# A change to a kernel

A Trainium2 kernel in raw Bass. Each change is traced through the code before it is run; then its result is given, and at the end why.

## The inputs

From the reference program:

~~~python
kernel_name = 'mk_seq_preln_d1_jaxref_r8_72e79f'
~~~

The reference program's inputs, by name, type and shape:

~~~text
L0_attn_x: float32 [2, 1024, 128]
L0_attn_W_attn: float32 [128, 384]
L0_attn_b_attn: float32 [384]
L0_attn_W_proj: float32 [128, 128]
L0_attn_b_proj: float32 [128]
L0_ffn_Wg: float32 [8, 128]
L0_ffn_W1: float32 [8, 512, 128]
L0_ffn_b1: float32 [8, 512]
L0_ffn_Wo: float32 [128, 256]
L0_ffn_bo: float32 [128]
~~~

## The kernel

This version passes the check below. Parts that the changes do not touch are left out, as marked.

~~~python
import concourse.bass as bass
from concourse import mybir
from contextlib import ExitStack
F32 = mybir.dt.float32
F32R = mybir.dt.float32r
U32 = mybir.dt.uint32
ALU = mybir.AluOpType
ACT = mybir.ActivationFunctionType
AX = mybir.AxisListType
P = 128
B, T, C = 2, 1024, 128
H, DH = 16, 8
WIN, POOLED, LEVELS = 64, 8, 4
NB = T // WIN
GH = 4
NG = H // GH
UNITS = B * NG
LK = LEVELS * POOLED
GK = GH * (LK - POOLED)
TT = T // P
SLOTS = 3
HR = GH * DH
VC = HR + GH
SR = SLOTS * HR
E, HID = 8, 256
TOPK = 2
LN_EPS, GATE_EPS = 1e-5, 1e-9
QSCALE = 1.0 / float(DH) ** 0.5
PAD = WIN
C_IDENT = 0
C_BAND = C_IDENT + P
C_POOLM = C_BAND + WIN
POOLC = sum(P // (POOLED << l) for l in range(LEVELS))
C_VMASK = C_POOLM + POOLC
C_DEN = C_VMASK + HR
C_IOTA = C_DEN + GH
C_HEAD = C_IOTA + E
C_BARRED = C_HEAD + GH
C_COLS = C_BARRED + WIN
def shape_constants(np):
    c = np.zeros((P, C_COLS), np.float32)
    c[:, C_IDENT:C_IDENT + P] = np.eye(P)
    key, qry = np.arange(P)[:, None], np.arange(WIN)[None, :]
    c[:, C_BAND:C_BAND + WIN] = np.where((key > qry) & (key <= qry + WIN), np.finfo(np.float32).max, 0.0)
    c[:, C_BARRED:C_BARRED + WIN] = np.where((key > qry) & (key <= qry + WIN), 0.0, -2.0 ** 127)
    weight = POOLED * 2.0 ** ((np.arange(P) % LK) // POOLED)
    at = C_POOLM
    for l in range(LEVELS):
        n = POOLED << l
        for i in range(P // n):
            c[i * n:(i + 1) * n, at] = 1.0 / n
            at += 1
    for j in range(GH):
        c[j * LK:(j + 1) * LK, C_VMASK + j * DH:C_VMASK + (j + 1) * DH] = weight[:LK, None]
        c[j * LK:(j + 1) * LK, C_DEN + j] = weight[:LK]
    c[:, C_IOTA:C_IOTA + E] = np.arange(E)
    for r in range(SR + 2 * GH):
        c[r, C_HEAD + r % GH] = 1.0
    return c
def weights_by_input(np, inputs):
    def paired(w, bias):
        rows = np.array(w, np.float32)
        rows[C - 1] = bias
        last = np.array(np.broadcast_to(w[C - 1], w.shape), np.float32)
        last[C - 1] = 0.0
        return rows, last
    def by_row(w):
        w = np.array(w, np.float32)
        for t in range(2):
            part = w[..., t * C:(t + 1) * C]
            part[...] = part.reshape(part.shape[:-1] + (NG, GH, DH)).swapaxes(-1, -3).reshape(part.shape).copy()
        return w
    wqkv, wqkv_last = paired(by_row(inputs["L0_attn_W_attn"]), by_row(inputs["L0_attn_b_attn"]))
    w1, w1_last = paired(np.asarray(inputs["L0_ffn_W1"]).transpose(2, 0, 1).reshape(C, E * 2 * HID), np.asarray(inputs["L0_ffn_b1"]).reshape(-1))
    wg, wg_last = paired(np.asarray(inputs["L0_ffn_Wg"]).T, 0.0)
    wo = np.asarray(inputs["L0_ffn_Wo"]).T.reshape(2, P, C).transpose(1, 0, 2)
    return {
        "x": inputs["L0_attn_x"], "wqkv": np.stack([wqkv, wqkv_last], 1), "w_proj": inputs["L0_attn_W_proj"], "b_proj": inputs["L0_attn_b_proj"],
        "wg": np.stack([wg, wg_last], 1), "w1": np.stack([w1.reshape(C, E, 2 * HID), w1_last.reshape(C, E, 2 * HID)], 2), "wo": wo,
        "b_o": inputs["L0_ffn_bo"], "shape_constants": shape_constants(np),
    }
GENERAL = {"xT", "pl", "qd", "kd", "k0", "qk", "kp", "v", "pv", "guard", "shiftT", "shiftR", "proj", "x2T", "gatelog", "hidT", "y"}
ACT_LAST = {"v", "hidT", "shiftR"}
ACT_FIRST = {"xT", "qk", "kp", "x2T", "qd", "kd", "k0"}
APART = {"k0"}
LAG = 3
GUARD_AT = [4, 3, 2, 2, 2, 2, 2]
DIRECT = [0, 1, 2, 4]
HEADS_BY_DVE = [("heads", u, j) for u in DIRECT for j in (2, 3)]
SPU = 2 + NB // 2
def schedule():
    s = [("stat", 0, 0), ("stat", 0, 1), ("apply", 0, 0), ("apply", 0, 1), ("xT", 0, 0), ("pl", 0), ("xT", 0, 1)]
    s += [("qd", 0), ("kd", 0), ("qd", 1), *[("heads", 0, j) for j in range(GH)], ("k0", 0), ("k0", 1)]
    s += [("guard", 0, 0), ("guard", 0, 1), ("shift", 0), ("keys lo", 0), ("keys lo", 1), ("qk", 0, 0, 0), ("qk", 0, 0, 1)]
    s += [("shiftR", 0), ("shiftR", 1), ("shift load", 0)]
    unmasked, local, norms = [], [], []
    def mask():
        s.append(("mask",) + unmasked.pop(0))
    def attend():
        u, k = local.pop(0)
        s.append(("out", u, k))
        if k % 4 == 1:
            s.extend(norms)
            norms.clear()
        if k % 4 == 3:
            norms.append(("values", u, k // 4))
        if k == NB // 2 - 1:
            norms.append(("norm", u))
    beside = {
        0: {0: [("v", 0, 0)], 1: [("v", 0, 1), ("kd", 1)], 2: [*[("heads", 1, j) for j in range(GH)], ("pv", 0, 0)], 3: [("pv", 0, 1)],
            4: [("qk", 0, 1, 0)], 5: [("qk", 0, 1, 1), ("pv", 0, 2)], 6: [("kp", 0)], 7: [("pv", 0, 3)]},
        1: {0: [("kd", 2)], 1: [("stat", 1, 0)], 2: [("heads", 2, j) for j in range(GH)], 4: [("stat", 1, 1)], 5: [("apply", 1, 0)],
            7: [("apply", 1, 1)], 8: [("xT", 1, 0)], 9: [("pl", 1)]},
        2: {0: [("xT", 1, 1)], 1: [("kp", 1)], 3: [("qk", 1, 0, 0)], 4: [("qk", 1, 0, 1)], 5: [("kd", 4)], 6: [("qk", 1, 1, 0)],
            7: [("heads", 4, j) for j in range(GH)], 8: [("qk", 1, 1, 1)]},
        3: {0: [("pv", 1, 0)], 1: [("pv", 1, 1)], 3: [("pv", 1, 2)], 5: [("pv", 1, 3)], 7: [("v", 1, 0)], 9: [("v", 1, 1)]},
        5: {0: [("rden", 0)], 6: [("spread", 0, 0)], 7: [("spread", 0, 1), ("proj", 0, 0)], 8: [("proj", 0, 1)], 9: [("stat2", 0, 0)]},
        6: {0: [("stat2", 0, 1)], 1: [("apply2", 0, 0)], 3: [("apply2", 0, 1)], 4: [("x2T", 0, 0)], 8: [("gate weights",), ("x2T", 0, 1)]},
        7: {0: [("gatelog", 0, 0)], 3: [("gatelog", 0, 1)], 4: [("gatelog", 0, 2)], 5: [("gatelog", 0, 3)],
            6: [("gate", 0, 0), ("gate", 0, 1)], 8: [("gate", 0, 2)]},
    }
    for i, (u, at) in enumerate([(4, 6), (4, 8), (5, 6), (5, 8), (6, 5), (6, 7), (7, 0), (7, 1)]):
        beside.setdefault(u, {}).setdefault(at, []).append(("w1", i))
    for u in range(UNITS):
        for i in range(SPU):
            s.append(("score", u, i))
            if unmasked:
                mask()
# ... lines 129 to 149 left out
    beside = {
        (0, 4): [("rden", 1)], (2, 4): [("spread", 1, 0), ("spread", 1, 1)], (3, 1): [("proj", 1, 0)],
        (3, 3): [("stat2", 1, 0)], (3, 5): [("proj", 1, 1)], (4, 2): [("stat2", 1, 1)], (4, 6): [("apply2", 1, 0)],
        (4, 7): [("apply2", 1, 1)], (5, 2): [("x2T", 1, 0)], (5, 4): [("x2T", 1, 1)], (6, 0): [("gatelog", 1, 0)],
        (6, 1): [("gatelog", 1, 1)], (6, 2): [("gatelog", 1, 2), ("gatelog", 1, 3), ("gate", 1, 0), ("gate", 1, 1)],
        (6, 5): [("gate", 1, 2)], (7, 7): [("gate", 1, 3)],
# ... lines 156 to 165 left out
SCHEDULE = schedule()
GEN = [s for s in SCHEDULE if s[0] in GENERAL]
GEN_AT = {s: n for n, s in enumerate(GEN)}
GEN_FIRST = [5, 6, 7, 0, 1, 2, 4, 5, 6, 7, 2, 1, 6, 7]
GEN_BANK = GEN_FIRST + [5 + n % 3 for n in range(len(GEN) - len(GEN_FIRST))]
GEN_PREV = [max([m for m in range(n) if GEN_BANK[m] == GEN_BANK[n]], default=None) for n in range(len(GEN))]
GEN_LAST = {b: max(n for n in range(len(GEN_FIRST)) if GEN_FIRST[n] == b) for b in (0, 1, 2, 4)}
SCORE_BANKS = 3
HID_BANKS = 5
P_RING = 5
SIG_RING, TMP_RING = 3, 5
LAST_BY_PE = 2
LAST_EXPERTS = [(B * TT - 1, e) for e in range(E - LAST_BY_PE, E)]
STAGES = 2
BARRED_BY_PE = (2, 5)
IDLE = {("xT", 0, 0): 22, ("guard", 0, 0): 4, ("score", 0, 0): 2}
IDLE_POOLING = 4
LN_TILES = TT // 2
def build(nc, x_d, wqkv_d, wproj_d, bproj_d, wg_d, w1_d, wo_d, bo_d, const_d, out_d):
    ctx = ExitStack()
    with ctx:
        def sb(name, shape, dt=F32):
            return ctx.enter_context(nc.sbuf_tensor(name, shape, dt))
        def sem(name):
            return ctx.enter_context(nc.semaphore(name))
# ... lines 191 to 196 left out
        denom = sb("denom", [P, T])
        wqkv = sb("wqkv_sb", [P, 2, 3 * C])[:, :, :]
        wqkv_parts = sb("wqkv_parts", [P, 2, 3 * C], F32R)
        wqkv_hi, wqkv_lo = (wqkv_parts[:, n, :] for n in range(2))
        w3_hi = sb("w3_hi", [P, 2, SLOTS, HR], F32R)
        w3_lo = sb("w3_lo", [P, 2, SLOTS, HR], F32R)
        wk3 = sb("wk3", [P, NG - 1, SLOTS, HR])
        w3 = wqkv[:, 0, 0:2 * C].rearrange("p (t r g) -> p t r g", t=2, g=NG)[:, :, :, 0].unsqueeze(2).broadcast_to([P, 2, SLOTS, HR])
        dcomp = sb("dcomp", [P, P])
        stage = denom[WIN:WIN + VC, :]
        q_dram = [nc.dram_tensor(f"q_rows{b}", (SLOTS * P, T), F32).ap() for b in range(B)]
        k_dram = [nc.dram_tensor(f"k_rows{b}", (2 * P, T), F32).ap() for b in range(B)]
        r_dram = [nc.dram_tensor(f"r_rows{b}", (H, T), F32).ap() for b in range(B)]
        p_dram = [nc.dram_tensor(f"p_rows{b}", (SLOTS * P, NB * LK), F32).ap() for b in range(B)]
        wproj = sb("wproj", [P, C])
        bproj_b = sb("bproj_b", [P, C])
        bo_b = sb("bo_b", [P, C])
        xT_hi = sb("xT_hi", [P, PAD + T], F32R)
        xT_lo = sb("xT_lo", [P, PAD + T], F32R)
        xpool = sb("xpool", [P, NB + LEVELS, LEVELS, POOLED])
        arena = sb("arena", [P, 4, T], F32R)
        q_hi, q_lo, k_hi, k_lo = (arena[:, n, :] for n in range(4))
        kpool = sb("kpool", [P, 2, NB * LK], F32R)
        kpool_hi, kpool_lo = kpool[:, 0, :], kpool[:, 1, :]
# ... lines 221 to 228 left out
        pkm = [sb(f"pkm{i}", [P, NB, GH, LK], F32R) for i in range(2)]
# ... lines 230 to 248 left out
        x2T = [(xT_hi, xT_lo), (kst[0], kst[1])]
# ... lines 250 to 261 left out
        hidT = [r.rearrange("p (a q) -> p a q", a=2) for r in ring[SIG_RING + TMP_RING + 2:]]
# ... lines 263 to 270 left out
        bank = [ctx.enter_context(nc.psum_tensor(f"bank{i}", [P, 512], F32)) for i in range(8)]
        def gen_bank(step):
            return bank[GEN_BANK[GEN_AT[step]]]
        x_in = [sem(f"x_in{b}") for b in range(3)]
# ... lines 275 to 281 left out
        wqkv_whole, wqkv_high = sem("wqkv_whole"), sem("wqkv_high")
# ... lines 283 to 286 left out
        gen_full = sem("gen_full")
        gen_hi = sem("gen_hi")
        gen_dve = sem("gen_dve")
# ... lines 290 to 294 left out
        qst_in = [sem(f"qst_in{i}") for i in range(2)]
        kst_in = [sem(f"kst_in{i}") for i in range(2)]
        qmk_in = [sem(f"qmk_in{i}") for i in range(2)]
        pkm_ready = sem("pkm_ready")
        shift_in = [sem(f"shift_in{i}") for i in range(2)]
        shift_heads_in = [sem(f"shift_heads_in{i}") for i in range(2)]
        pkm_in = [sem(f"pkm_in{i}") for i in range(2)]
        q_spilled, k_spilled, p_spilled = ([sem(f"{n}_spilled{b}") for b in range(B)] for n in ("q", "k", "p"))
        value_in = sem("value_in")
        score_full, exp_done, out_done, norm_done, vaug_ready = (sem(n) for n in ("score_full", "exp_done", "out_done", "norm_done", "vaug_ready"))
        spread_done, r_spilled = sem("spread_done"), sem("r_spilled")
        w1_whole, w1_high, w1_ready = sem("w1_whole"), sem("w1_high"), sem("w1_ready")
        wg_ready = sem("wg_ready")
        gsub_ready, gexp_ready = sem("gsub_ready"), sem("gexp_ready")
# ... lines 309 to 311 left out
        def wait_gen_done(eng, step):
            before = GEN[:GEN_AT[step] + 1]
            if step[0] in APART:
                eng.wait_ge(k0_done, sum(s[0] in APART for s in before))
            elif step[0] in ACT_LAST:
                eng.wait_ge(gen_act, sum(s[0] in ACT_LAST for s in before))
            else:
                eng.wait_ge(gen_dve, sum(s[0] not in ACT_LAST and s[0] not in APART for s in before))
        def barred_by_pe(lo):
            return lo % (NB // 2) in BARRED_BY_PE
        def wait_prob(eng, lo):
            if barred_by_pe(lo):
                eng.wait_ge(exp_done, lo // (NB // 2) * SPU + 2 + lo % (NB // 2) + 1)
            else:
                eng.wait_ge(mask_done, sum(not barred_by_pe(k) for k in range(lo + 1)))
        def wait_gen_full(eng, step):
            eng.wait_ge(gen_full, GEN_AT[step] + 1)
        def wait_gen_hi(eng, step):
            eng.wait_ge(gen_hi, sum(s[0] in ACT_FIRST for s in GEN[:GEN_AT[step] + 1]))
        def wait_unit_loads(eng, u, *sems):
            for pair, counts in sems:
                eng.wait_ge(pair[u % 2], 16 * sum(counts[u % 2:u + 1:2]))
        def head_columns(eng, u, j):
            wait_gen_done(eng, ("kd", u))
            if u >= 2:
                eng.wait_ge(score_full, (u - 2) * SPU + 2)
            out = pkm[u % 2][0:SR, :, j, :]
            src = pks[:, :].bitcast(F32).rearrange("p (c k) -> p c k", k=LK)
            mine = const[0:SR, C_HEAD + j:C_HEAD + j + 1]
            if ("heads", u, j) in HEADS_BY_DVE:
                eng.tensor_scalar(out, src, mine, None, ALU.mult).then_inc(pkm_ready, 1)
            else:
                eng.activation(out, src, ACT.Copy, scale=mine).then_inc(pkm_ready, 1)
        QST, KST, QMK = (qst_in, [0, 3, 3, 3, 3, 1, 1, 1]), (kst_in, [0, 3, 3, 3, 2, 2, 2, 2]), (qmk_in, [GH] * UNITS)
        SHIFT, SHIFT_HEADS = (shift_in, [0] + [1] * (UNITS - 1)), (shift_heads_in, [1] * UNITS)
        PKM = (pkm_in, [0 if u in DIRECT else GH for u in range(UNITS)])
        block = ctx.enter_context(nc.Block())
        @block.sync
        def _(sp):
            xv = x_d.rearrange("b (t p) c -> b p t c", p=P)
            sp.dma_start(xres[:, 0:TT // 2, :], xv[0, :, 0:TT // 2, :]).then_inc(x_in[0], 16)
            sp.dma_start(xres[:, TT // 2:TT, :], xv[0, :, TT // 2:TT, :]).then_inc(x_in[1], 16)
# ... lines 354 to 360 left out
            def move(dst, src):
                return sp.dma_start(dst.bitcast(F32), src.bitcast(F32))
            def load_w1(n):
                if n >= STAGES:
                    sp.wait_ge(w1_ready, n - STAGES + 1)
                sp.dma_start(w1_stage[n % STAGES][:, :, :], w1_d[:, n]).then_inc(w1_in[n % STAGES], 16)
            def spill(dst, src, loaded):
                move(dst, src).then_inc(loaded, 16)
            def spill_queries(b):
                wait_gen_done(sp, ("qk", b, 0, 1))
                spill(q_dram[b][0:P, :], q_hi, q_spilled[b])
                spill(q_dram[b][P:SLOTS * P, :].rearrange("(n p) t -> p n t", n=2), arena[:, 0:2, :], q_spilled[b])
            def spill_keys(b):
                wait_gen_done(sp, ("qk", b, 1, 1))
                spill(k_dram[b].rearrange("(n p) t -> p n t", n=2), arena[:, 2:4, :], k_spilled[b])
            def spill_pooled(b):
                wait_gen_done(sp, ("kp", b))
                spill(p_dram[b][2 * P:SLOTS * P, :], kpool_hi, p_spilled[b])
                spill(p_dram[b][0:2 * P, :].rearrange("(n p) t -> p n t", n=2), kpool[:, :, :], p_spilled[b])
            def load_queries(u):
                b, g, s = u // NG, u % NG, u % 2
                if u >= 2:
                    sp.wait_ge(score_full, (u - 2) * SPU + 2)
                    if u < 7:
                        wait_unit_loads(sp, u - 2, QMK)
                if u <= NG:
                    wait_gen_done(sp, ("qk", b, 0, 1))
                    for n, src in enumerate((q_hi, q_hi, q_lo)):
                        move(qst[s][n * HR:(n + 1) * HR, :], src[g:P:NG, :]).then_inc(qst_in[s], 16)
                    return
                sp.wait_ge(q_spilled[b], 32)
                sp.dma_start(qst[s][0:SR, :].bitcast(F32), q_dram[b][g:SLOTS * P:NG, :]).then_inc(qst_in[s], 16)
            def load_pooled(u):
                b, g, s = u // NG, u % NG, u % 2
                sp.wait_ge(p_spilled[b], 32)
                sp.wait_ge(score_full, (u - 2) * SPU + 2)
                for j in range(GH):
                    sp.dma_start(pkm[s][j:SR:GH, :, j, :].bitcast(F32),
                                 p_dram[b][GH * j + g:SLOTS * P:GH * NG, :].rearrange("r (c k) -> r c k", k=LK)).then_inc(pkm_in[s], 16)
            def load_keys(u):
                b, g, s = u // NG, u % NG, u % 2
                if u >= 2:
                    sp.wait_ge(score_full, (u - 1) * SPU)
                if u < NG:
                    wait_gen_done(sp, ("qk", 0, 1, 1))
                    for n, src in enumerate((k_hi, k_lo, k_hi)):
                        move(kst[s][n * HR:(n + 1) * HR, PAD:], src[g:P:NG, :]).then_inc(kst_in[s], 16)
                    return
                sp.wait_ge(k_spilled[b], 16)
                sp.dma_start(kst[s][0:2 * HR, PAD:].bitcast(F32), k_dram[b][g:2 * P:NG, :]).then_inc(kst_in[s], 16)
                sp.dma_start(kst[s][2 * HR:SR, PAD:].bitcast(F32), k_dram[b][g:P:NG, :]).then_inc(kst_in[s], 16)
            def load_head_queries(u):
                b, g, s = u // NG, u % NG, u % 2
                if u == 0:
                    wait_gen_done(sp, ("qd", 1))
                    sp.wait_ge(queries_blank, 1)
                elif u <= NG:
                    wait_unit_loads(sp, u, QST)
                    if u == 1:
                        sp.wait_ge(blank_act, 3)
                for j in range(GH):
                    if u <= NG:
                        move(qmk[s][j:SR:GH, j, :], qst[s][j:SR:GH, :]).then_inc(qmk_in[s], 16)
                    else:
                        sp.dma_start(qmk[s][j:SR:GH, j, :].bitcast(F32), q_dram[b][GH * j + g:SLOTS * P:GH * NG, :]).then_inc(qmk_in[s], 16)
            def gather_outputs(u):
                g = u % NG
                rows = slice(g * HR, (g + 1) * HR)
                sp.wait_ge(norm_done, u + 1)
                if u == NG:
                    wait_gen_full(sp, ("proj", 0, 1))
                    sp.wait_ge(rden_in, 16)
                sp.dma_start(dcomp[rows, :], stage[HR:VC, :]).then_inc(den_in, 16)
                sp.dma_start(attT[rows, :], stage[0:HR, :]).then_inc(value_in, 16)
            def load_reciprocals(b):
                sp.wait_ge(rden_ready, b + 1)
                if b:
                    sp.wait_ge(spread_done, 2)
                else:
                    sp.wait_ge(out_done, 8 * NG)
                sp.dma_start(r_dram[b], dcomp[:, :]).then_inc(r_spilled, 16)
                sp.wait_ge(r_spilled, 16 * (b + 1))
                sp.dma_start(rden, r_dram[b].unsqueeze(1).broadcast_to([H, DH, T])).then_inc(rden_in, 16)
            load_head_queries(0)
            load_queries(1)
            load_head_queries(1)
            load_keys(1)
            load_queries(2)
            spill_pooled(0)
            for u in range(1, UNITS):
                if u + 1 < UNITS:
                    load_keys(u + 1)
                    load_head_queries(u + 1)
                if u == NG - 2:
                    gather_outputs(u - 1)
                    spill_pooled(1)
                    load_queries(u + 2)
                    spill_queries(1)
                    spill_keys(1)
                    continue
                if u == NG + 1:
                    load_reciprocals(0)
                if u + 2 < UNITS:
                    load_queries(u + 2)
                    if u + 2 not in DIRECT:
                        load_pooled(u + 2)
                if u == NG:
                    gather_outputs(u - 1)
                if NG - 1 <= u < UNITS - 1:
                    for n in range(2):
                        load_w1(2 * (u - NG + 1) + n)
                if u < UNITS - 1 and u != NG:
# ... lines 473 to 482 left out
        def _(gp):
            steps = [0]
            def then(ins):
                steps[0] += 1
                ins.then_inc(pool_step, 1)
                gp.wait_ge(pool_step, steps[0])
            then(gp.memset(nhalf[:, :], -0.5))
            def rstd_of(n):
                cols = slice(LN_TILES * (n % 2), LN_TILES * (n % 2 + 1))
                gp.wait_ge(veps_ready, n + 1)
                gp.tensor_tensor(rstd[:, cols], veps[:, cols], nhalf[:, cols], ALU.pow).then_inc(rstd_ready, 1)
                if n >= 2 * B:
                    gp.wait_ge(rstd_ready, n + 1)
                    then(gp.tensor_tensor(nmr[:, cols], mv[:, cols, 0], rstd[:, cols], ALU.mult))
                    gp.tensor_scalar(nmr[:, cols], nmr[:, cols], -1.0, None, ALU.mult).then_inc(nmr_ready, 1)
            def add_bproj(b):
                gp.wait_ge(xn_ready, 2 * (b + 1))
                gp.wait_ge(late_in, 80)
                gp.tensor_tensor(xres[:, b * TT:(b + 1) * TT, :], xres[:, b * TT:(b + 1) * TT, :],
                                 bproj_b[:, :].unsqueeze(1).broadcast_to([P, TT, C]), ALU.add).then_inc(xb_ready, 1)
            def values_of(hu):
                u, h = hu // 2, hu % 2
                b, g = u // NG, u % NG
                if hu >= 2:
                    gp.wait_ge(out_done, 4 * (hu - 1))
                half = NB // 2
                for j in range(GH):
                    c0 = (g * GH + j) * DH
                    ins = gp.tensor_copy(vaug[hu % 2][:, :, j, j * DH:(j + 1) * DH], vwin[:, h * half:(h + 1) * half, c0:c0 + DH])
                ins.then_inc(vaug_ready, 1)
            def blank_queries(i):
                gp.memset(qmk[i][:, :, :].bitcast(F32), 0.0).then_inc(queries_blank, 1)
            def low_wqkv():
                gp.wait_ge(wqkv_high, 2)
                gp.wait_ge(xn_ready, 2)
                gp.tensor_tensor(w3_lo[:, :, :, :], w3, w3_hi[:, :, :, :].bitcast(F32), ALU.subtract).then_inc(wqkv_ready, 1)
                gp.tensor_tensor(wqkv_lo[:, :], wqkv[:, 0, :], wqkv_hi[:, :].bitcast(F32), ALU.subtract).then_inc(wqkv_ready, 1)
            def constants():
                gp.wait_ge(const_in, 16)
                gp.tensor_copy(ident_r[:, :], ident)
                gp.tensor_copy(bar, const[:, C_BARRED:C_BARRED + WIN]).then_inc(bar_ready, 1)
                for b in range(B):
                    ins = gp.tensor_copy(vpool[b][:, :, :, HR:VC].rearrange("p c g d -> p (c g) d"),
                                         const[:, C_DEN:C_DEN + GH].unsqueeze(1).broadcast_to([P, NB * NG, GH]))
                then(ins)
                for i in range(2):
                    gp.tensor_copy(pkm[i][SR:SR + 2 * GH, :, :, :],
                                   const[SR:SR + 2 * GH, C_HEAD:C_HEAD + GH].unsqueeze(1).unsqueeze(3).broadcast_to([2 * GH, NB, GH, LK])).then_inc(heads_ready, 1)
                    gp.wait_ge(heads_ready, i + 1)
            def half_windows(b, n):
                wait_gen_done(gp, ("v", b, n))
                k = 4 if n == 0 else 3
                if n == 0 and b:
                    gp.wait_ge(vaug_ready, UNITS)
                    gp.wait_ge(xb_ready, 1)
                    gp.wait_ge(rstd_ready, 2 * B)
                elif b == 0 and n:
                    gp.wait_ge(vaug_ready, 1)
                then(gp.tensor_copy(vwin[WIN:P, 8 * n:8 * n + 7:2, :], vwin[0:WIN, 8 * n + 1:8 * n + 8:2, :]))
                then(gp.tensor_copy(vwin[0:WIN, 8 * n + 2:8 * n + 2 * k + 1:2, :], vwin[WIN:P, 8 * n + 1:8 * n + 2 * k:2, :]))
            def whole_wqkv():
                gp.wait_ge(wqkv_in, 16)
                gp.tensor_tensor(wqkv[:, 0, :], wqkv[:, 0, :], wqkv[:, 1, :], ALU.subtract).then_inc(wqkv_whole, 1)
# ... lines 546 to 559 left out
            def whole_w1(n):
                st = w1_stage[n % STAGES]
                gp.wait_ge(w1_in[n % STAGES], 16 * (n // STAGES + 1))
                gp.tensor_tensor(st[:, 0, :], st[:, 0, :], st[:, 1, :], ALU.subtract).then_inc(w1_whole, 1)
            adds = 0
            for step in SCHEDULE:
# ... lines 566 to 591 left out
        def _(act):
            act.dma_start(wqkv, wqkv_d).then_inc(wqkv_in, 16)
            act.wait_ge(zeros_ready, 1)
            def blank_values(i):
                act.activation(vaug[i][:, :, :, :].rearrange("p c j d -> p (c j d)"), zeros[:, 0:1].broadcast_to([P, NB // 2 * GH * VC]),
                               ACT.Copy).then_inc(blank_act, 1)
            for i in range(2):
                blank_values(i)
            act.wait_ge(wqkv_whole, 1)
            act.activation(wqkv_hi[:, :], wqkv[:, 0, :], ACT.Copy).then_inc(wqkv_high, 1)
            act.activation(w3_hi[:, :, :, :], w3, ACT.Copy).then_inc(wqkv_high, 1)
            act.activation(wk3[:, :, :, :], wqkv[:, 0, C:2 * C].rearrange("p (r g) -> p g r", g=NG)[:, 0:NG - 1, :].unsqueeze(2)
                           .broadcast_to([P, NG - 1, SLOTS, HR]), ACT.Copy).then_inc(wqkv_high, 1)
            act.activation(qmk[1][:, :, :], zeros[:, 0:1].unsqueeze(2).broadcast_to([P, GH, T]), ACT.Copy).then_inc(blank_act, 1)
            sc = lo = hn = 0
            for step in SCHEDULE:
                kind = step[0]
                if kind == "xT":
                    _, b, n = step
                    wait_gen_full(act, step)
                    act.activation(xT_hi[:, PAD + 512 * n:PAD + 512 * (n + 1)], gen_bank(step)[:, :], ACT.Copy).then_inc(gen_hi, 1)
                elif kind == "qk":
                    _, b, t, n = step
# ... lines 615 to 618 left out
                    act.activation(arena[:, 2 * t, 512 * n:512 * (n + 1)], gen_bank(step)[:, :], ACT.Copy,
                                   scale=(QSCALE, 1.0)[t]).then_inc(gen_hi, 1)
                elif kind == "qd":
                    n = step[1]
                    wait_gen_full(act, step)
                    act.activation(qst[0][0:SR, 512 * n:512 * (n + 1)], gen_bank(step)[0:SR, :], ACT.Copy, scale=QSCALE).then_inc(gen_hi, 1)
                elif kind == "k0":
                    n = step[1]
                    wait_gen_full(act, step)
                    act.activation(kst[0][0:SR, PAD + 512 * n:PAD + 512 * (n + 1)], gen_bank(step)[0:SR, :], ACT.Copy).then_inc(gen_hi, 1)
                elif kind == "kd":
                    u = step[1]
                    wait_gen_full(act, step)
                    if u:
                        act.wait_ge(pkm_ready, GH * DIRECT.index(u))
                    act.activation(pks[:, :], gen_bank(step)[0:SR, :], ACT.Copy).then_inc(gen_hi, 1)
                elif kind == "shiftR":
                    h = step[1]
                    wait_gen_full(act, step)
                    act.activation(qst[0][SR:SR + 2 * GH, 512 * h:512 * (h + 1)], gen_bank(step)[SR:SR + 2 * GH, :], ACT.Copy).then_inc(gen_act, 1)
                elif kind == "shift load":
                    u = step[1]
                    s = u % 2
                    if u == 0:
                        wait_gen_done(act, ("shiftR", 1))
                        act.wait_ge(queries_blank, 1)
                        act.dma_start(qmk[0][SR:SR + 2, :, :].bitcast(F32),
                                      qst[0][SR:SR + 2 * GH, :].bitcast(F32)).then_inc(shift_heads_in[0], 16)
                    else:
                        wait_gen_done(act, ("shiftT", u))
                        if u == 1:
                            act.wait_ge(blank_act, 3)
                        if u == 2:
                            wait_unit_loads(act, 0, SHIFT_HEADS)
                        act.dma_start(qst[s][SR:SR + 2 * GH, :].bitcast(F32), nshiftT[:, :].bitcast(F32)).then_inc(shift_in[s], 16)
                        act.dma_start(qmk[s][SR:SR + 2, :, :].bitcast(F32), nshiftT[:, :].bitcast(F32)).then_inc(shift_heads_in[s], 16)
                elif kind == "kp":
                    b = step[1]
                    wait_gen_full(act, step)
                    if b:
                        act.wait_ge(p_spilled[0], 32)
                    act.activation(kpool_hi, gen_bank(step)[:, :], ACT.Copy).then_inc(gen_hi, 1)
                elif kind == "v":
                    _, b, n = step
                    wait_gen_full(act, step)
                    if b:
                        act.wait_ge(vaug_ready, UNITS)
                    full = gen_bank(step)[:, :].rearrange("p (w c) -> p w c", w=4)
                    act.activation(vwin[:, 8 * n + 1:8 * n + 8:2, :], full, ACT.Copy).then_inc(gen_act, 1)
                elif kind == "w1":
                    n = step[1]
                    act.wait_ge(w1_whole, n + 1)
                    if n == 0:
                        act.wait_ge(p_spilled[1], 32)
                    elif n == 4:
                        act.wait_ge(pkm_ready, GH * len(DIRECT))
                    act.activation(w1T_hi[n], w1_stage[n % STAGES][:, 0, :], ACT.Copy).then_inc(w1_high, 1)
                elif kind == "x2T":
                    _, b, n = step
                    wait_gen_full(act, step)
                    act.activation(x2T[b][0][:, PAD + 512 * n:PAD + 512 * (n + 1)], gen_bank(step)[:, :], ACT.Copy).then_inc(gen_hi, 1)
                elif kind == "apply2":
                    _, b, n = step
# ... lines 682 to 689 left out
                elif kind == "score":
                    _, u, i = step
                    act.wait_ge(score_full, sc + 1)
                    if i < 2:
                        if u >= 2:
# ... lines 695 to 718 left out
                elif kind == "hidden":
                    act.wait_ge(hid_full, hn + 1)
                    if hn == 0:
                        act.wait_ge(out_done, 8 * UNITS)
                    if hn >= SIG_RING:
                        act.wait_ge(hid_done, hn - SIG_RING + 1)
# ... lines 725 to 734 left out
        def _(dve):
            steps = [0]
            def then(ins):
                steps[0] += 1
                ins.then_inc(dve_step, 1)
                dve.wait_ge(dve_step, steps[0])
# ... lines 741 to 755 left out
            def normalise(tiles):
                o = LN_TILES * (lns[1] % 2)
                lns[1] += 1
                dve.wait_ge(rstd_ready, lns[1])
                for i, t in enumerate(tiles):
                    ins = dve.tensor_scalar(xnorm[:, t, 0:C - 1], xres[:, t, 0:C - 1], mv[:, o + i, 0:1], rstd[:, o + i:o + i + 1], ALU.subtract, ALU.mult)
                return ins
            def tiles_of(b, n):
                return range(b * TT + 4 * n, b * TT + 4 * n + 4)
# ... lines 765 to 805 left out
            for step in SCHEDULE:
                kind = step[0]
                if kind in GENERAL and kind not in ACT_LAST and kind not in APART:
                    bk = gen_bank(step)
                    (wait_gen_hi if kind in ACT_FIRST else wait_gen_full)(dve, step)
                if kind == "stat":
                    _, b, n = step
                    dve.wait_ge(x_in[n if b == 0 else 2], 16)
                    statistics(tiles_of(b, n))
                elif kind == "apply":
                    normalise(tiles_of(*step[1:])).then_inc(xn_ready, 1)
                elif kind == "xT":
                    _, b, n = step
                    cols = slice(PAD + 512 * n, PAD + 512 * (n + 1))
                    dve.tensor_tensor(xT_lo[:, cols], bk[:, :], xT_hi[:, cols].bitcast(F32), ALU.subtract).then_inc(gen_dve, 1)
                elif kind == "pl":
                    sums = bk[:, 0:TT * POOLC].rearrange("p (t n) -> p t n", n=POOLC)
# ... lines 823 to 829 left out
                    dve.tensor_copy(xpool[:, 8:NB, 3, :].rearrange("p r (t two) -> p r t two", two=2),
                                    sums[:, 0:4, 28:30].unsqueeze(1).broadcast_to([P, 8, 4, 2])).then_inc(gen_dve, 1)
                elif kind == "qd":
                    n = step[1]
                    cols = slice(512 * n, 512 * (n + 1))
                    low = slice(2 * HR, SR)
                    dve.scalar_tensor_tensor(qst[0][low, cols], bk[low, :], QSCALE, qst[0][low, cols].bitcast(F32), ALU.mult, ALU.subtract)\
                       .then_inc(gen_dve, 1)
                elif kind == "kd":
                    low = slice(HR, 2 * HR)
                    dve.tensor_tensor(pks[low, :], bk[low, :], pks[low, :].bitcast(F32), ALU.subtract).then_inc(gen_dve, 1)
                elif kind == "keys lo":
                    n = step[1]
                    cols = slice(PAD + 512 * n, PAD + 512 * (n + 1))
                    low = slice(HR, 2 * HR)
                    wait_gen_hi(dve, ("k0", n))
                    dve.tensor_tensor(kst[0][low, cols], gen_bank(("k0", n))[low, :], kst[0][low, cols].bitcast(F32), ALU.subtract)\
                       .then_inc(k0_done, 1)
                elif kind == "qk":
                    _, b, t, n = step
                    cols = slice(512 * n, 512 * (n + 1))
                    dve.scalar_tensor_tensor(arena[:, 2 * t + 1, cols], bk[:, :], (QSCALE, 1.0)[t],
                                             arena[:, 2 * t, cols].bitcast(F32), ALU.mult, ALU.subtract).then_inc(gen_dve, 1)
                elif kind == "kp":
                    dve.tensor_tensor(kpool_lo, bk[:, :], kpool_hi.bitcast(F32), ALU.subtract).then_inc(gen_dve, 1)
                elif kind == "pv":
                    _, b, m = step
                    dve.tensor_tensor(vpool[b][:, 4 * m:4 * m + 4, :, 0:HR].rearrange("p c g (j d) -> p (c g) j d", j=GH),
                                      bk[:, 0:4 * HR].rearrange("p (n d) -> p n d", d=DH).unsqueeze(2).broadcast_to([P, 4 * NG, GH, DH]),
                                      const[:, C_VMASK:C_VMASK + HR].rearrange("p (j d) -> p j d", j=GH).unsqueeze(1)
                                      .broadcast_to([P, 4 * NG, GH, DH]), ALU.mult).then_inc(gen_dve, 1)
                elif kind == "guard":
                    _, u, m = step
                    if u and m == 0:
                        dve.wait_ge(shift_ready, u)
                        wait_gen_full(dve, ("shiftT", u - 1) if u > 1 else ("shiftR", 1))
                    dve.tensor_reduce(nshift[:, :, :].rearrange("p j i -> p i j")[:, 4 * m:4 * m + 4, :],
                                      bk[:, 0:4 * GK].rearrange("p (i j k) -> p i j k", i=4, j=GH), AX.X, ALU.max, negate=True).then_inc(gen_dve, 1)
                elif kind == "shift":
                    u = step[1]
                    wait_gen_done(dve, ("guard", u, 1))
                    then(dve.tensor_copy(nshift_parts[:, 0, :, :], nshift[:, :, :]))
                    dve.tensor_tensor(nshift_parts[:, 1, :, :], nshift[:, :, :], nshift_parts[:, 0, :, :].bitcast(F32), ALU.subtract)\
                       .then_inc(shift_ready, 1)
                elif kind == "shiftT":
                    u = step[1]
                    if u > 1:
                        wait_unit_loads(dve, u - 1, SHIFT, SHIFT_HEADS)
                    dve.tensor_copy(nshiftT[:, :], bk[0:2 * GH * TT, 0:P]).then_inc(gen_dve, 1)
                elif step in HEADS_BY_DVE:
                    head_columns(dve, *step[1:])
                elif kind == "mask":
                    _, u, k = step
                    if not barred_by_pe(lo):
                        dve.wait_ge(exp_done, u * SPU + 2 + k + 1)
                        tile = prob[lo % P_RING][:, :, :, :].rearrange("p c j q -> p (c j) q")
                        dve.tensor_tensor(tile, tile, band.unsqueeze(1).broadcast_to([P, 2 * GH, WIN]), ALU.min).then_inc(mask_done, 1)
                    lo += 1
                elif kind == "rden":
# ... lines 889 to 896 left out
                elif kind == "proj":
# ... lines 898 to 900 left out
                    dve.tensor_tensor(xres[:, tiles, :], xres[:, tiles, :], bk[:, :].rearrange("p (t c) -> p t c", t=4), ALU.add)\
                       .then_inc(gen_dve, 1)
                elif kind == "stat2":
                    _, b, n = step
# ... lines 905 to 952 left out
        def _(pe):
            def split3(out, lhs, rhs, start=True, stop=True):
                pe.matmul(out, lhs[0], rhs[0], start=start, stop=False)
                pe.matmul(out, lhs[0], rhs[1], start=False, stop=False)
                return pe.matmul(out, lhs[1], rhs[0], start=False, stop=stop)
# ... lines 958 to 960 left out
            for step in SCHEDULE:
# ... lines 962 to 986 left out
                elif kind == "qd" or kind == "k0":
                    n, t = step[1], int(kind == "k0")
                    pe.wait_ge(wqkv_ready, 1)
                    wait_gen_done(pe, ("xT", 0, n))
                    cols = slice(PAD + 512 * n, PAD + 512 * (n + 1))
                    ins = split3(bk[0:SR, :], tuple(w[:, t, :, :].rearrange("p n r -> p (n r)") for w in (w3_hi, w3_lo)), (xT_hi[:, cols], xT_lo[:, cols]))
                elif kind == "kd":
                    u = step[1]
                    pe.wait_ge(wqkv_high, 3)
                    wait_gen_done(pe, ("pl", u // NG))
                    ins = pe.matmul(bk[0:SR, :], wk3[:, u % NG, :, :].rearrange("p n r -> p (n r)"), xpool[:, 0:NB, :, :].rearrange("p c l k -> p (c l k)"), start=True, stop=True)
                elif kind == "qk":
                    _, b, t, n = step
                    pe.wait_ge(wqkv_ready, 2)
                    wait_gen_done(pe, ("xT", b, n))
                    cols = slice(PAD + 512 * n, PAD + 512 * (n + 1))
                    ins = split3(bk[:, :], (wq, wk)[t], (xT_hi[:, cols], xT_lo[:, cols]))
                elif kind == "kp":
                    wait_gen_done(pe, ("pl", step[1]))
                    ins = pe.matmul(bk[:, :], wqkv[:, 0, C:2 * C], xpool[:, 0:NB, :, :].rearrange("p c l k -> p (c l k)"), start=True, stop=True)
                elif kind == "v":
                    _, b, n = step
                    wait_gen_done(pe, ("xT", b, n))
                    for i in range(4):
                        t = 4 * n + i
                        rows = slice(PAD + t * P, PAD + (t + 1) * P)
                        out = bk[:, i * C:(i + 1) * C]
                        ins = split3(out, (xT_hi[:, rows], xT_lo[:, rows]), wv)
                elif kind == "pv":
                    _, b, m = step
                    wait_gen_done(pe, ("pl", b))
                    for i in range(4):
                        keys = xpool[:, 4 * m + i, :, :].rearrange("p l k -> p (l k)")
# ... lines 1020 to 1022 left out
                elif kind == "guard":
                    _, u, m = step
                    if u == 0:
                        wait_gen_done(pe, ("qd", 1))
                    else:
                        wait_unit_loads(pe, u, QST)
                    if u in DIRECT:
                        pe.wait_ge(pkm_ready, GH * (DIRECT.index(u) + 1))
                    else:
                        wait_unit_loads(pe, u, PKM)
                    for i in range(4):
                        t = 4 * m + i
                        ins = pe.matmul(bk[:, i * GK:(i + 1) * GK], qst[u % 2][0:SR, t * P:(t + 1) * P],
                                        pkm[u % 2][0:SR, 2 * t, :, POOLED:LK], start=True, stop=True)
                elif kind == "shiftR":
                    pe.wait_ge(shift_ready, 1)
# ... lines 1039 to 1056 left out
                elif kind == "gatelog":
                    _, b, n = step
                    wait_gen_done(pe, ("x2T", b, 1))
                    pe.wait_ge(wg_ready, 1)
                    for t in (2 * n, 2 * n + 1):
# ... lines 1062 to 1078 left out
                elif kind == "y":
                    t = step[1]
                    wait_gen_done(pe, ("hidT", t))
                    if t == 0:
                        pe.wait_ge(late_in, 80)
# ... lines 1084 to 1164 left out
def kernel(**inputs):
# ... lines 1166 to 1170 left out
    for name, a in weights_by_input(np, inputs).items():
        arrays[name] = np.ascontiguousarray(a)
        args.append(nc.dram_tensor(name, arrays[name].shape, mybir.dt.from_np(arrays[name].dtype), kind="ExternalInput").ap())
    args.append(nc.dram_tensor("out", (B, T, C), F32, kind="ExternalOutput").ap())
# ... lines 1175 to 1178 left out
~~~

## The check

Each version is built for the chip and then run in the instruction-level simulator with its race detector on. The run must end, and the outputs must be finite and agree with the reference within bounds. A version can fail by a data race, a semaphore race, a deadlock, NaN or inf, wrong values, a read of memory that it has not written, or a refusal by the build. The simulator fills memory that was never written with NaN and refuses most reads of bytes that still belong to an earlier tile.

## Change 1, to the kernel above

~~~diff
--- before.py
+++ after.py
@@ -79,14 +79,13 @@
         "wg": np.stack([wg, wg_last], 1), "w1": np.stack([w1.reshape(C, E, 2 * HID), w1_last.reshape(C, E, 2 * HID)], 2), "wo": wo,
         "b_o": inputs["L0_ffn_bo"], "shape_constants": shape_constants(np),
     }
-GENERAL = {"xT", "pl", "qd", "kd", "k0", "qk", "kp", "v", "pv", "guard", "shiftT", "shiftR", "proj", "x2T", "gatelog", "hidT", "y"}
+GENERAL = {"xT", "pl", "qd", "kd", "k0", "qk", "v", "pv", "guard", "shiftT", "shiftR", "proj", "x2T", "gatelog", "hidT", "y"}
 ACT_LAST = {"v", "hidT", "shiftR"}
-ACT_FIRST = {"xT", "qk", "kp", "x2T", "qd", "kd", "k0"}
+ACT_FIRST = {"xT", "qk", "x2T", "qd", "kd", "k0"}
 APART = {"k0"}
 LAG = 3
-GUARD_AT = [4, 3, 2, 2, 2, 2, 2]
-DIRECT = [0, 1, 2, 4]
-HEADS_BY_DVE = [("heads", u, j) for u in DIRECT for j in (2, 3)]
+GUARD_AT = [4, 3, 4, 3, 3, 3, 3]
+HEADS_BY_DVE = [("heads", u, j) for u in range(UNITS) for j in (2, 3)]
 SPU = 2 + NB // 2
 def schedule():
     s = [("stat", 0, 0), ("stat", 0, 1), ("apply", 0, 0), ("apply", 0, 1), ("xT", 0, 0), ("pl", 0), ("xT", 0, 1)]
@@ -108,18 +107,20 @@
             norms.append(("norm", u))
     beside = {
         0: {0: [("v", 0, 0)], 1: [("v", 0, 1), ("kd", 1)], 2: [*[("heads", 1, j) for j in range(GH)], ("pv", 0, 0)], 3: [("pv", 0, 1)],
-            4: [("qk", 0, 1, 0)], 5: [("qk", 0, 1, 1), ("pv", 0, 2)], 6: [("kp", 0)], 7: [("pv", 0, 3)]},
-        1: {0: [("kd", 2)], 1: [("stat", 1, 0)], 2: [("heads", 2, j) for j in range(GH)], 4: [("stat", 1, 1)], 5: [("apply", 1, 0)],
-            7: [("apply", 1, 1)], 8: [("xT", 1, 0)], 9: [("pl", 1)]},
-        2: {0: [("xT", 1, 1)], 1: [("kp", 1)], 3: [("qk", 1, 0, 0)], 4: [("qk", 1, 0, 1)], 5: [("kd", 4)], 6: [("qk", 1, 1, 0)],
-            7: [("heads", 4, j) for j in range(GH)], 8: [("qk", 1, 1, 1)]},
+            4: [("qk", 0, 1, 0)], 5: [("qk", 0, 1, 1), ("pv", 0, 2)], 7: [("pv", 0, 3)]},
+        1: {1: [("stat", 1, 0)], 4: [("stat", 1, 1)], 5: [("apply", 1, 0)],
+            7: [("apply", 1, 1)], 8: [("xT", 1, 0)]},
+        2: {0: [("xT", 1, 1)], 1: [("pl", 1)], 3: [("qk", 1, 0, 0)], 4: [("qk", 1, 0, 1)], 6: [("qk", 1, 1, 0)], 8: [("qk", 1, 1, 1)]},
         3: {0: [("pv", 1, 0)], 1: [("pv", 1, 1)], 3: [("pv", 1, 2)], 5: [("pv", 1, 3)], 7: [("v", 1, 0)], 9: [("v", 1, 1)]},
         5: {0: [("rden", 0)], 6: [("spread", 0, 0)], 7: [("spread", 0, 1), ("proj", 0, 0)], 8: [("proj", 0, 1)], 9: [("stat2", 0, 0)]},
         6: {0: [("stat2", 0, 1)], 1: [("apply2", 0, 0)], 3: [("apply2", 0, 1)], 4: [("x2T", 0, 0)], 8: [("gate weights",), ("x2T", 0, 1)]},
         7: {0: [("gatelog", 0, 0)], 3: [("gatelog", 0, 1)], 4: [("gatelog", 0, 2)], 5: [("gatelog", 0, 3)],
             6: [("gate", 0, 0), ("gate", 0, 1)], 8: [("gate", 0, 2)]},
     }
-    for i, (u, at) in enumerate([(4, 6), (4, 8), (5, 6), (5, 8), (6, 5), (6, 7), (7, 0), (7, 1)]):
+    for u in range(2, UNITS):
+        beside.setdefault(u - 1, {}).setdefault(0, []).append(("kd", u))
+        beside[u - 1].setdefault(2, []).extend(("heads", u, j) for j in range(GH))
+    for i, (u, at) in enumerate([(4, 6), (4, 8), (5, 7), (5, 9), (6, 5), (6, 7), (7, 0), (7, 1)]):
         beside.setdefault(u, {}).setdefault(at, []).append(("w1", i))
     for u in range(UNITS):
         for i in range(SPU):
@@ -200,14 +201,13 @@
         wqkv_hi, wqkv_lo = (wqkv_parts[:, n, :] for n in range(2))
         w3_hi = sb("w3_hi", [P, 2, SLOTS, HR], F32R)
         w3_lo = sb("w3_lo", [P, 2, SLOTS, HR], F32R)
-        wk3 = sb("wk3", [P, NG - 1, SLOTS, HR])
+        wk3 = sb("wk3", [P, NG, SLOTS, HR])
         w3 = wqkv[:, 0, 0:2 * C].rearrange("p (t r g) -> p t r g", t=2, g=NG)[:, :, :, 0].unsqueeze(2).broadcast_to([P, 2, SLOTS, HR])
         dcomp = sb("dcomp", [P, P])
         stage = denom[WIN:WIN + VC, :]
         q_dram = [nc.dram_tensor(f"q_rows{b}", (SLOTS * P, T), F32).ap() for b in range(B)]
         k_dram = [nc.dram_tensor(f"k_rows{b}", (2 * P, T), F32).ap() for b in range(B)]
         r_dram = [nc.dram_tensor(f"r_rows{b}", (H, T), F32).ap() for b in range(B)]
-        p_dram = [nc.dram_tensor(f"p_rows{b}", (SLOTS * P, NB * LK), F32).ap() for b in range(B)]
         wproj = sb("wproj", [P, C])
         bproj_b = sb("bproj_b", [P, C])
         bo_b = sb("bo_b", [P, C])
@@ -298,8 +298,7 @@
         pkm_ready = sem("pkm_ready")
         shift_in = [sem(f"shift_in{i}") for i in range(2)]
         shift_heads_in = [sem(f"shift_heads_in{i}") for i in range(2)]
-        pkm_in = [sem(f"pkm_in{i}") for i in range(2)]
-        q_spilled, k_spilled, p_spilled = ([sem(f"{n}_spilled{b}") for b in range(B)] for n in ("q", "k", "p"))
+        q_spilled, k_spilled = ([sem(f"{n}_spilled{b}") for b in range(B)] for n in ("q", "k"))
         value_in = sem("value_in")
         score_full, exp_done, out_done, norm_done, vaug_ready = (sem(n) for n in ("score_full", "exp_done", "out_done", "norm_done", "vaug_ready"))
         spread_done, r_spilled = sem("spread_done"), sem("r_spilled")
@@ -344,7 +343,6 @@
                 eng.activation(out, src, ACT.Copy, scale=mine).then_inc(pkm_ready, 1)
         QST, KST, QMK = (qst_in, [0, 3, 3, 3, 3, 1, 1, 1]), (kst_in, [0, 3, 3, 3, 2, 2, 2, 2]), (qmk_in, [GH] * UNITS)
         SHIFT, SHIFT_HEADS = (shift_in, [0] + [1] * (UNITS - 1)), (shift_heads_in, [1] * UNITS)
-        PKM = (pkm_in, [0 if u in DIRECT else GH for u in range(UNITS)])
         block = ctx.enter_context(nc.Block())
         @block.sync
         def _(sp):
@@ -373,10 +371,6 @@
             def spill_keys(b):
                 wait_gen_done(sp, ("qk", b, 1, 1))
                 spill(k_dram[b].rearrange("(n p) t -> p n t", n=2), arena[:, 2:4, :], k_spilled[b])
-            def spill_pooled(b):
-                wait_gen_done(sp, ("kp", b))
-                spill(p_dram[b][2 * P:SLOTS * P, :], kpool_hi, p_spilled[b])
-                spill(p_dram[b][0:2 * P, :].rearrange("(n p) t -> p n t", n=2), kpool[:, :, :], p_spilled[b])
             def load_queries(u):
                 b, g, s = u // NG, u % NG, u % 2
                 if u >= 2:
@@ -390,13 +384,6 @@
                     return
                 sp.wait_ge(q_spilled[b], 32)
                 sp.dma_start(qst[s][0:SR, :].bitcast(F32), q_dram[b][g:SLOTS * P:NG, :]).then_inc(qst_in[s], 16)
-            def load_pooled(u):
-                b, g, s = u // NG, u % NG, u % 2
-                sp.wait_ge(p_spilled[b], 32)
-                sp.wait_ge(score_full, (u - 2) * SPU + 2)
-                for j in range(GH):
-                    sp.dma_start(pkm[s][j:SR:GH, :, j, :].bitcast(F32),
-                                 p_dram[b][GH * j + g:SLOTS * P:GH * NG, :].rearrange("r (c k) -> r c k", k=LK)).then_inc(pkm_in[s], 16)
             def load_keys(u):
                 b, g, s = u // NG, u % NG, u % 2
                 if u >= 2:
@@ -446,14 +433,12 @@
             load_head_queries(1)
             load_keys(1)
             load_queries(2)
-            spill_pooled(0)
             for u in range(1, UNITS):
                 if u + 1 < UNITS:
                     load_keys(u + 1)
                     load_head_queries(u + 1)
                 if u == NG - 2:
                     gather_outputs(u - 1)
-                    spill_pooled(1)
                     load_queries(u + 2)
                     spill_queries(1)
                     spill_keys(1)
@@ -462,8 +447,6 @@
                     load_reciprocals(0)
                 if u + 2 < UNITS:
                     load_queries(u + 2)
-                    if u + 2 not in DIRECT:
-                        load_pooled(u + 2)
                 if u == NG:
                     gather_outputs(u - 1)
                 if NG - 1 <= u < UNITS - 1:
@@ -600,8 +583,8 @@
             act.wait_ge(wqkv_whole, 1)
             act.activation(wqkv_hi[:, :], wqkv[:, 0, :], ACT.Copy).then_inc(wqkv_high, 1)
             act.activation(w3_hi[:, :, :, :], w3, ACT.Copy).then_inc(wqkv_high, 1)
-            act.activation(wk3[:, :, :, :], wqkv[:, 0, C:2 * C].rearrange("p (r g) -> p g r", g=NG)[:, 0:NG - 1, :].unsqueeze(2)
-                           .broadcast_to([P, NG - 1, SLOTS, HR]), ACT.Copy).then_inc(wqkv_high, 1)
+            act.activation(wk3[:, :, :, :], wqkv[:, 0, C:2 * C].rearrange("p (r g) -> p g r", g=NG).unsqueeze(2)
+                           .broadcast_to([P, NG, SLOTS, HR]), ACT.Copy).then_inc(wqkv_high, 1)
             act.activation(qmk[1][:, :, :], zeros[:, 0:1].unsqueeze(2).broadcast_to([P, GH, T]), ACT.Copy).then_inc(blank_act, 1)
             sc = lo = hn = 0
             for step in SCHEDULE:
@@ -630,7 +613,7 @@
                     u = step[1]
                     wait_gen_full(act, step)
                     if u:
-                        act.wait_ge(pkm_ready, GH * DIRECT.index(u))
+                        act.wait_ge(pkm_ready, GH * u)
                     act.activation(pks[:, :], gen_bank(step)[0:SR, :], ACT.Copy).then_inc(gen_hi, 1)
                 elif kind == "shiftR":
                     h = step[1]
@@ -652,12 +635,6 @@
                             wait_unit_loads(act, 0, SHIFT_HEADS)
                         act.dma_start(qst[s][SR:SR + 2 * GH, :].bitcast(F32), nshiftT[:, :].bitcast(F32)).then_inc(shift_in[s], 16)
                         act.dma_start(qmk[s][SR:SR + 2, :, :].bitcast(F32), nshiftT[:, :].bitcast(F32)).then_inc(shift_heads_in[s], 16)
-                elif kind == "kp":
-                    b = step[1]
-                    wait_gen_full(act, step)
-                    if b:
-                        act.wait_ge(p_spilled[0], 32)
-                    act.activation(kpool_hi, gen_bank(step)[:, :], ACT.Copy).then_inc(gen_hi, 1)
                 elif kind == "v":
                     _, b, n = step
                     wait_gen_full(act, step)
@@ -668,10 +645,8 @@
                 elif kind == "w1":
                     n = step[1]
                     act.wait_ge(w1_whole, n + 1)
-                    if n == 0:
-                        act.wait_ge(p_spilled[1], 32)
-                    elif n == 4:
-                        act.wait_ge(pkm_ready, GH * len(DIRECT))
+                    if n == 4:
+                        act.wait_ge(pkm_ready, GH * UNITS)
                     act.activation(w1T_hi[n], w1_stage[n % STAGES][:, 0, :], ACT.Copy).then_inc(w1_high, 1)
                 elif kind == "x2T":
                     _, b, n = step
@@ -850,8 +825,6 @@
                     cols = slice(512 * n, 512 * (n + 1))
                     dve.scalar_tensor_tensor(arena[:, 2 * t + 1, cols], bk[:, :], (QSCALE, 1.0)[t],
                                              arena[:, 2 * t, cols].bitcast(F32), ALU.mult, ALU.subtract).then_inc(gen_dve, 1)
-                elif kind == "kp":
-                    dve.tensor_tensor(kpool_lo, bk[:, :], kpool_hi.bitcast(F32), ALU.subtract).then_inc(gen_dve, 1)
                 elif kind == "pv":
                     _, b, m = step
                     dve.tensor_tensor(vpool[b][:, 4 * m:4 * m + 4, :, 0:HR].rearrange("p c g (j d) -> p (c g) j d", j=GH),
@@ -1001,9 +974,6 @@
                     wait_gen_done(pe, ("xT", b, n))
                     cols = slice(PAD + 512 * n, PAD + 512 * (n + 1))
                     ins = split3(bk[:, :], (wq, wk)[t], (xT_hi[:, cols], xT_lo[:, cols]))
-                elif kind == "kp":
-                    wait_gen_done(pe, ("pl", step[1]))
-                    ins = pe.matmul(bk[:, :], wqkv[:, 0, C:2 * C], xpool[:, 0:NB, :, :].rearrange("p c l k -> p (c l k)"), start=True, stop=True)
                 elif kind == "v":
                     _, b, n = step
                     wait_gen_done(pe, ("xT", b, n))
@@ -1026,10 +996,7 @@
                         wait_gen_done(pe, ("qd", 1))
                     else:
                         wait_unit_loads(pe, u, QST)
-                    if u in DIRECT:
-                        pe.wait_ge(pkm_ready, GH * (DIRECT.index(u) + 1))
-                    else:
-                        wait_unit_loads(pe, u, PKM)
+                    pe.wait_ge(pkm_ready, GH * (u + 1))
                     for i in range(4):
                         t = 4 * m + i
                         ins = pe.matmul(bk[:, i * GK:(i + 1) * GK], qst[u % 2][0:SR, t * P:(t + 1) * P],
~~~

### Trace

1. The diff, in order.
 - `GENERAL`, `ACT_FIRST`: "kp" goes. `GUARD_AT` becomes 4,3,4,3,3,3,3. `DIRECT` goes; `HEADS_BY_DVE` covers j=2,3 of all 8 units.
 - `schedule`: `kp` leaves. `pl 1` moves from (1,9) to (2,1). For u=2..7, `kd u` goes to (u-1,0) and its heads to (u-1,2). Two `w1` steps move to (5,7) and (5,9).
 - `wk3`: NG-1=3 groups become 4, in allocation and in the ACT copy.
 - `p_dram`, `pkm_in`, `p_spilled`, `PKM`, `spill_pooled`, `load_pooled` go.
 - ACT: `kd` waits `pkm_ready` >= GH*u; the `kp` branch goes; `w1` loses the `p_spilled[1]` wait, and n==4 waits GH*UNITS.
 - DVE and PE `kp` branches go; `guard` waits `pkm_ready` >= GH*(u+1).

2. `wk3`. The source `wqkv[:, 0, C:2 * C]` viewed "p g r" is [P,4,32], then [P,4,1,32], broadcast to [P,4,3,32]. The output is [P,4,3,32], the same rank as before. `kd 3` and `kd 7` read index u%NG=3, which now exists and is written by the same activation that gives the third `wqkv_high`. PE waits `wqkv_high` >= 3. Growth is 3*32*4=384 bytes a partition; the total cannot be formed from the printed lines. Closed for content.

3. Is `pks` overwritten while heads still read it? `head_columns` reads `pks` on ACT (j=0,1) and DVE (j=2,3), each adding 1 to `pkm_ready`. ACT at `kd u` waits GH*u: 4 at u=1, 12 at u=3, 28 at u=7. Units 0..u-1 yield exactly 4u, and the next unit's heads cannot start because they call `wait_gen_done(eng, ("kd", u))`. So the value 4u means that all earlier heads completed. DVE's rewrite of rows 32..63 follows the ACT write through `wait_gen_hi`. The heads then follow DVE's `gen_dve` increment.

4. Can different increments meet a `pkm_ready` wait? Two engines increment it, but within one unit every waiter wants the whole multiple of four: PE's guard 4(u+1), ACT's next `kd` the same. For guard 3, the value 16 needs all of unit 3; unit 4's heads lie behind ACT's wait for 16. The threshold is unambiguous.

5. `pkm[u % 2]` reuse. Heads 3 write `pkm[1]` rows 0..95, last read by guard 1 and by unit 1's first two scores. The wait is `score_full` >= (3-2)*10+2=12, the threshold the deleted `load_pooled` used for units 3, 5, 6, 7. Heads 7 wait 52. Those scores are schedule entries before (u-1,2), so ACT and DVE do not wait on something behind themselves. No DMA writes those rows any longer, so no mixed writers remain.

6. `xpool` across batches: does `pl 1` overwrite it before `kd 3` reads it? `beside[2][0]` becomes [xT 1 1, kd 3], and `pl 1` follows at (2,1). DVE's `pl` uses `wait_gen_full`, whose count includes `kd 3` and all earlier general steps, and the Trainium skill says TensorE matmuls start and complete in program order. The `pv 0` reads ended in unit 0. `kd 4` at (3,0) waits `wait_gen_done(pe, ("pl", 1))`. Both orders hold.

7. Bank tables. The first 14 general steps are xT, pl, xT, qd, kd, qd, k0, k0, guard, guard, qk, qk, shiftR, shiftR; none changes, so `GEN_FIRST` still lines up. Later banks are 5+n%3, with `GEN_PREV` and the `gen_*` counts recomputed from the new list. Two `kp` entries vanish from every engine's count alike. Nothing stale stays.

8. Guard placement against heads. The lines expanding `GUARD_AT` are left out. Taken as the slot in unit u for guard u+1, guard 2 is at (1,3) after heads 2 at (1,2), guard 3 at (2,4), guard 7 at (6,3). Every value exceeds 2, and 4 was already in use for unit 0. So PE's wait on `pkm_ready` concerns steps earlier in the common schedule.

9. SP queue: does removing pooled transfers or delaying `w1` make a cycle? At u=1 it issues load_keys(2) (score_full 10), head queries 2, load_queries(3) (12). Guard 3 at (2,4) needs only that. At u=2: gather_outputs(1), load_queries(4), waiting `qk 1 0 1` at (2,4), then the spills to (2,8). Guard 4 at (3,3) comes later. At u=5: load_queries(7), threshold 52, stands before load_w1(4) and (5), which wait `w1_ready` 3 and 4, that is `w1 2` at (5,7) and `w1 3` at (5,9). Guard 7 at (6,3) needs neither. At u=6, load_w1(6) and (7) wait 5 and 6, for (6,5) and (6,7); load_keys(7) and head queries 7 precede them. No cycle appears in the printed waits.

10. The dropped `p_spilled[1]` wait before `w1T_hi[0]`. It ordered the spill DMA's read of `kpool`; that DMA, and both `kp` writers of `kpool`, are gone. It also implied that `kp 1` had read `wqkv` and `xpool`. ACT has meanwhile waited `gen_full` for `v 1 1` at (3,9), which covers every earlier PE read including `pv 1`. The remaining question is whether `w1T_hi[0..3]` alias something the new `kd 5..7` still read (`xpool`, `wk3`, `pks`). Their definitions are left out, so this cannot be decided here.

11. n==4 at (6,5). The wait is 4*8=32. The heads total 8*4=32, the last at (6,2), earlier on both ACT and DVE, so it is reachable. ACT also waited `gen_full` for `kd 7` at (6,0), so PE's reads of `xpool` and `wk3` are over, and 32 covers DVE's last read of `pks`. That retargeting fits the extended use.

12. Values. The deleted path arranged key rows as hi, lo, hi per group (`kpool_hi, kpool_lo`, then `kpool_hi` at 2P). `pks` is hi in all three slots with slot 1 replaced by the low part: hi, lo, hi. Queries are hi, hi, lo. Row r of a group belongs to head r%GH through `C_HEAD`, the same split as `pkm[s][j:SR:GH, :, j, :]`. The zero off-head entries that were left by earlier heads are now rewritten by the mask multiplication. The product is the same.

13. Leftover names: `DIRECT`, `PKM`, `p_spilled` and `p_dram` have no remaining printed use; `kpool` is still allocated, and `kp` no longer writes it.

14. Weighing: no printed line leads to a failure. The riskiest new access is heads 3, 5, 6, 7 writing `pkm` from the single `pks`, closed by `act.wait_ge(pkm_ready, GH * u)` and the `score_full` wait. The residue is the unseen aliasing of `w1T_hi[0..3]`, and the extra 384 bytes. The forecast is a pass.

Verdict before the run: it passes the check (chance of passing: 80 in 100).

### Result

The version passed the check. It also gave the right result on a Trainium2 chip.

## Why change 1 passed

A near version failed with a data race:

~~~text
RaceCondition: Single-core race (core 0)
WRITE(xpool) without proper synchronization with prior op READ(xpool) which is PE instruction #420, but this WRITE is only synchronized with PE instructions through #407.
Prior Instruction I-3320 :  PE Matmult wait:S[gen_dve]>=2 out=[dt.float32@bank6_set:[[512, 96], [1, 512]]] in=[dt.float32@xpool_set:[[640, 128], [1, 512]], dt.float32@wk3_set+288:[[384, 128], [1, 96]]] start_tensor_calc=True stop_tensor_calc=True tile_size=(128, 128) tile_position=(0, 0)  update:S[gen_full]++1
[cut]
~~~

From that version to this one:

~~~diff
--- before.py
+++ after.py
@@ -110,6 +110,6 @@
             4: [("qk", 0, 1, 0)], 5: [("qk", 0, 1, 1), ("pv", 0, 2)], 7: [("pv", 0, 3)]},
         1: {1: [("stat", 1, 0)], 4: [("stat", 1, 1)], 5: [("apply", 1, 0)],
-            7: [("apply", 1, 1)], 8: [("xT", 1, 0)], 9: [("pl", 1)]},
-        2: {0: [("xT", 1, 1)], 3: [("qk", 1, 0, 0)], 4: [("qk", 1, 0, 1)], 6: [("qk", 1, 1, 0)], 8: [("qk", 1, 1, 1)]},
+            7: [("apply", 1, 1)], 8: [("xT", 1, 0)]},
+        2: {0: [("xT", 1, 1)], 1: [("pl", 1)], 3: [("qk", 1, 0, 0)], 4: [("qk", 1, 0, 1)], 6: [("qk", 1, 1, 0)], 8: [("qk", 1, 1, 1)]},
         3: {0: [("pv", 1, 0)], 1: [("pv", 1, 1)], 3: [("pv", 1, 2)], 5: [("pv", 1, 3)], 7: [("v", 1, 0)], 9: [("v", 1, 1)]},
         5: {0: [("rden", 0)], 6: [("spread", 0, 0)], 7: [("spread", 0, 1), ("proj", 0, 0)], 8: [("proj", 0, 1)], 9: [("stat2", 0, 0)]},
~~~

The place most easily broken is `xpool`, which has one copy for both batches. The change makes `kd 3` a new reader of batch 0's pooled columns: PE multiplies `wk3[:, u % NG, ...]` by `xpool[:, 0:NB, :, :]`. The DVE step `pl 1` rewrites that buffer for batch 1.

DVE's only printed ordering against PE there is `wait_gen_full(dve, step)`, that is `gen_full >= GEN_AT[step] + 1`. It covers general steps up to `pl 1` in the schedule and none after it. In this version `kd 3` is appended to unit 2's slot 0, after `("xT", 1, 1)`, and `("pl", 1)` stands at slot 1. So `kd 3` has the lower index, and the count that `pl 1` waits for includes its matmul. The Trainium skill states that matmuls start and complete in program order.

The near version had `9: [("pl", 1)]` in unit 1, before `kd 3`. Its message names that reader: a PE matmul on `xpool` with `wk3_set+288`, and 288 = 3*96 is group 3. The write was synchronized with PE only through #407, while the read is #420. Moving `pl 1` two slots later, past `xT 1 1` and `kd 3`, closes the race.

The trace in hindsight. The forecast was right. Step 6 decided it: it placed `kd 3` before `pl 1` and named `wait_gen_full` as the closing line.

A recount finds no false number in the trace, step 9 included. Step 14 ranked the `pkm` writes as "The riskiest new access"; the near run shows it was the `xpool` read of `kd 3`.

Step 8 rested on the left-out `GUARD_AT` expansion, step 10 on left-out aliases. The pass settles, for the simulator, the aliasing of `w1T_hi[0..3]` and the 384 bytes; the chip gave the right result.

To carry over. When a change adds a later reader of a single-copy buffer, check that the step refilling it stands after that reader in the order its semaphore count covers, since `gen_full >= GEN_AT[step] + 1` protects only earlier entries.
